# Moving the last step of the first expert layer's gated activation from VectorE to ScalarE and GpSimd, with the state-input products issued one step earlier

A Trainium2 kernel in raw Bass, reviewed for correctness before it was run.

## The reference

~~~python
import numpy as np
import jax
import jax.numpy as jnp
def _softmax(x, axis=-1):
    return jax.nn.softmax(x, axis=axis)
def _gelu(x):
    return jax.nn.gelu(x, approximate=True)
def _silu(x):
    return jax.nn.silu(x)
def _sigmoid(x):
    return jax.nn.sigmoid(x)
def _layernorm(x, axis=-1, eps=1e-05):
    m = jnp.mean(x, axis=axis, keepdims=True)
    v = jnp.var(x, axis=axis, keepdims=True)
    return (x - m) / jnp.sqrt(v + eps)
def _scatter_add(tgt, idx, src, axis=0):
    return tgt.at[idx].add(src)
def _segment_sum(src, seg, n):
    return jax.ops.segment_sum(src, seg, n)
kernel_name = 'mk_xattn_ffn_d2_seqx_r4_0dec0f'
def setup_inputs(seed: int=0):
    np.random.seed(seed)
    _w = jnp.asarray
    def _rec_inputs():
        import jax
        import jax.numpy as jnp
        _rk = jax.random.key(seed)
        x = 7.22e-05 + 1 * jax.random.normal(jax.random.fold_in(_rk, 1), (4, 512, 512), jnp.float32)
        _lenS = 512 - jax.random.randint(jax.random.fold_in(_rk, 7), (4,), 0, max(1, 512 // 4) + 1, jnp.int32)
        _lenS2 = 512 - jax.random.randint(jax.random.fold_in(_rk, 8), (4,), 0, max(1, 512 // 4) + 1, jnp.int32)
        _ctx_1024P = jax.random.normal(jax.random.fold_in(_rk, 11), (4, 16, 256), jnp.float32)
        _ctx_1024c = jax.random.dirichlet(jax.random.fold_in(_rk, 511), 0.3 * jnp.ones((16,), jnp.float32), (4, 512))
        _ctx_1024t = jnp.einsum('bsk,bkd->bsd', _ctx_1024c, _ctx_1024P)
        _ctx_1024t = _ctx_1024t * jax.lax.rsqrt(jnp.mean(jnp.square(_ctx_1024t)) + 1e-12) * 0.953939
        ctx_1024 = 2.81802e-05 + 1.00001 * (_ctx_1024t + 0.3 * jax.random.normal(jax.random.fold_in(_rk, 611), (4, 512, 256), jnp.float32))
        return (x, ctx_1024)
    x, ctx_1024 = _rec_inputs()
    def _L0_xattn_setup():
        import jax, jax.numpy as jnp
        import numpy as np
        key = jax.random.key(seed)
        ks = jax.random.split(key, 6)
        B, L, N, C, D = (8, 128, 512, 256, 128)
        return {'teacher_logits': jax.random.normal(ks[0], (B, L, N), dtype=jnp.float32), 'teacher_features': jax.random.normal(ks[1], (B, N, C), dtype=jnp.float32), 'Wq': jax.random.normal(ks[2], (D, C), dtype=jnp.float32) * (1.0 / np.sqrt(C)), 'bq': jnp.zeros((D,), dtype=jnp.float32), 'Wk': jax.random.normal(ks[3], (D, C), dtype=jnp.float32) * (1.0 / np.sqrt(C)), 'bk': jnp.zeros((D,), dtype=jnp.float32)}
    _L0_xattn_all = _L0_xattn_setup()
    _L0_xattn_in = {k: v for k, v in _L0_xattn_all.items() if k in ('Wq', 'bq', 'Wk', 'bk')}
    del _L0_xattn_all
    def _L0_ffn_setup():
        import jax, jax.numpy as jnp
        import numpy as np
        B, T, D, F, E, K = (2, 256, 512, 192, 16, 2)
        key = jax.random.key(seed)
        k0, k1, k2, k3, k4 = jax.random.split(key, 5)
        scale = 0.02
        return {'x': jax.random.normal(k0, (B, T, D), dtype=jnp.float32), 'router_w': jax.random.normal(k1, (D, E), dtype=jnp.float32) * scale, 'gate_w': jax.random.normal(k2, (E, D, F), dtype=jnp.float32) * scale, 'up_w': jax.random.normal(k3, (E, D, F), dtype=jnp.float32) * scale, 'down_w': jax.random.normal(k4, (E, F, D), dtype=jnp.float32) * scale}
    _L0_ffn_all = _L0_ffn_setup()
    _L0_ffn_in = {k: v for k, v in _L0_ffn_all.items() if k in ('router_w', 'gate_w', 'up_w', 'down_w')}
    del _L0_ffn_all
    def _L1_xattn_setup():
        import jax, jax.numpy as jnp
        import numpy as np
        B_, L_, D_MODEL = (4, 512, 256)
        D_STATE, D_CONV, EXPAND = (16, 4, 2)
        D_INNER = EXPAND * D_MODEL
        DT_RANK = (D_MODEL + 15) // 16
        def silu(x):
            return x * jax.nn.sigmoid(x)
        key = jax.random.key(seed)
        ks = jax.random.split(key, 10)
        f32 = jnp.float32
        hidden_states = jax.random.normal(ks[0], (B_, L_, D_MODEL), dtype=f32)
        z = jax.random.normal(ks[1], (B_, D_INNER, L_), dtype=f32)
        in_proj_w = jax.random.normal(ks[2], (D_INNER, D_MODEL), dtype=f32) * 0.02
        conv_w = jax.random.normal(ks[3], (D_INNER, 1, D_CONV), dtype=f32) * 0.1
        conv_b = jax.random.normal(ks[4], (D_INNER,), dtype=f32) * 0.02
        x_proj_w = jax.random.normal(ks[5], (DT_RANK + 2 * D_STATE, D_INNER), dtype=f32) * 0.02
        dt_proj_w = jax.random.uniform(ks[6], (D_INNER, DT_RANK), dtype=f32, minval=-DT_RANK ** (-0.5), maxval=DT_RANK ** (-0.5))
        dt = jnp.exp(jax.random.uniform(ks[7], (D_INNER,), dtype=f32, minval=np.log(0.001), maxval=np.log(0.1)))
        dt_proj_b = jnp.log(jnp.expm1(dt))
        A_log = jnp.log(jnp.broadcast_to(jnp.arange(1, D_STATE + 1, dtype=f32), (D_INNER, D_STATE)))
        D = jnp.ones((D_INNER,), f32)
        return {'hidden_states': hidden_states, 'z': z, 'in_proj_w': in_proj_w, 'conv_w': conv_w, 'conv_b': conv_b, 'x_proj_w': x_proj_w, 'dt_proj_w': dt_proj_w, 'dt_proj_b': dt_proj_b, 'A_log': A_log, 'D': D}
    _L1_xattn_all = _L1_xattn_setup()
    _L1_xattn_in = {k: v for k, v in _L1_xattn_all.items() if k in ('in_proj_w', 'conv_w', 'conv_b', 'x_proj_w', 'dt_proj_w', 'dt_proj_b', 'A_log', 'D')}
    del _L1_xattn_all
    def _L1_ffn_setup():
        import jax, jax.numpy as jnp
        import numpy as np
        B, S, D = (2, 1024, 512)
        E, DFF = (8, 2048)
        TOP_K = 2
        key = jax.random.key(seed)
        ks = jax.random.split(key, 4)
        scale_in = 1.0 / np.sqrt(D)
        scale_ff = 1.0 / np.sqrt(DFF)
        return {'hidden_states': jax.random.normal(ks[0], (B, S, D), dtype=jnp.float32), 'gate_w': jax.random.normal(ks[1], (E, D), dtype=jnp.float32) * scale_in, 'w1': jax.random.normal(ks[2], (E, D, DFF), dtype=jnp.float32) * scale_in, 'b1': jnp.zeros((E, DFF), dtype=jnp.float32), 'w2': jax.random.normal(ks[3], (E, DFF, D), dtype=jnp.float32) * scale_ff, 'b2': jnp.zeros((E, D), dtype=jnp.float32)}
    _L1_ffn_all = _L1_ffn_setup()
    _L1_ffn_in = {k: v for k, v in _L1_ffn_all.items() if k in ('gate_w', 'w1', 'b1', 'w2', 'b2')}
    del _L1_ffn_all
    return {'x': x, 'ctx_1024': ctx_1024, 'L0_xattn_Wq': _L0_xattn_in['Wq'], 'L0_xattn_bq': _L0_xattn_in['bq'], 'L0_xattn_Wk': _L0_xattn_in['Wk'], 'L0_xattn_bk': _L0_xattn_in['bk'], 'L0_ffn_router_w': _L0_ffn_in['router_w'], 'L0_ffn_gate_w': _L0_ffn_in['gate_w'], 'L0_ffn_up_w': _L0_ffn_in['up_w'], 'L0_ffn_down_w': _L0_ffn_in['down_w'], 'L1_xattn_in_proj_w': _L1_xattn_in['in_proj_w'], 'L1_xattn_conv_w': _L1_xattn_in['conv_w'], 'L1_xattn_conv_b': _L1_xattn_in['conv_b'], 'L1_xattn_x_proj_w': _L1_xattn_in['x_proj_w'], 'L1_xattn_dt_proj_w': _L1_xattn_in['dt_proj_w'], 'L1_xattn_dt_proj_b': _L1_xattn_in['dt_proj_b'], 'L1_xattn_A_log': _L1_xattn_in['A_log'], 'L1_xattn_D': _L1_xattn_in['D'], 'L1_ffn_gate_w': _L1_ffn_in['gate_w'], 'L1_ffn_w1': _L1_ffn_in['w1'], 'L1_ffn_b1': _L1_ffn_in['b1'], 'L1_ffn_w2': _L1_ffn_in['w2'], 'L1_ffn_b2': _L1_ffn_in['b2']}
def reference(x, ctx_1024, L0_xattn_Wq, L0_xattn_bq, L0_xattn_Wk, L0_xattn_bk, L0_ffn_router_w, L0_ffn_gate_w, L0_ffn_up_w, L0_ffn_down_w, L1_xattn_in_proj_w, L1_xattn_conv_w, L1_xattn_conv_b, L1_xattn_x_proj_w, L1_xattn_dt_proj_w, L1_xattn_dt_proj_b, L1_xattn_A_log, L1_xattn_D, L1_ffn_gate_w, L1_ffn_w1, L1_ffn_b1, L1_ffn_w2, L1_ffn_b2):
    import jax
    import jax.numpy as jnp
    def _L0_xattn_ref(teacher_logits, teacher_features, Wq, bq, Wk, bk):
        import jax, jax.numpy as jnp
        import numpy as np
        query = jnp.einsum('bnc,dc->bnd', teacher_features, Wq) + bq
        key = jnp.einsum('bnc,dc->bnd', teacher_features, Wk) + bk
        energy = jnp.einsum('bnd,bmd->bnm', query, key)
        attention = jax.nn.softmax(energy, axis=-1)
        x_m = jnp.einsum('bln,bmn->blm', teacher_logits, attention)
        return x_m
    def _L0_ffn_ref(x, router_w, gate_w, up_w, down_w):
        import jax, jax.numpy as jnp
        import numpy as np
        B, T, D, F, E, K = (2, 256, 512, 192, 16, 2)
        scores = jnp.einsum('btd,de->bte', x, router_w).astype(jnp.float32)
        probs = jax.nn.softmax(scores, axis=-1)
        routing_weights, routing_idx = jax.lax.top_k(probs, K)
        routing_weights = routing_weights / jnp.sum(routing_weights, axis=-1, keepdims=True)
        routing_weights = routing_weights.astype(x.dtype)
        one_hot = jax.nn.one_hot(routing_idx, E, dtype=x.dtype)
        combine = jnp.einsum('btk,btke->bte', routing_weights, one_hot)
        g = jnp.einsum('btd,edf->ebtf', x, gate_w)
        u = jnp.einsum('btd,edf->ebtf', x, up_w)
        h = jax.nn.silu(g) * u
        expert_out = jnp.einsum('ebtf,efd->ebtd', h, down_w)
        out = jnp.einsum('ebtd,bte->btd', expert_out, combine)
        return out
    def _L1_xattn_ref(hidden_states, z, in_proj_w, conv_w, conv_b, x_proj_w, dt_proj_w, dt_proj_b, A_log, D):
        import jax, jax.numpy as jnp
        import numpy as np
        B_, L_, D_MODEL = (4, 512, 256)
        D_STATE, D_CONV, EXPAND = (16, 4, 2)
        D_INNER = EXPAND * D_MODEL
        DT_RANK = (D_MODEL + 15) // 16
        def silu(x):
            return x * jax.nn.sigmoid(x)
        Bsz, L, _ = hidden_states.shape
        d_inner, _, d_conv = conv_w.shape
        dt_rank = dt_proj_w.shape[1]
        d_state = A_log.shape[1]
        x = jnp.einsum('bld,ed->bel', hidden_states, in_proj_w)
        xc = jax.lax.conv_general_dilated(x, conv_w, window_strides=(1,), padding=[(d_conv - 1, 0)], feature_group_count=d_inner, dimension_numbers=('NCH', 'OIH', 'NCH'))
        x = silu(xc + conv_b[None, :, None])
        x_dbl = jnp.einsum('bdl,ed->bel', x, x_proj_w)
        dt_low, Bm, Cm = jnp.split(x_dbl, [dt_rank, dt_rank + d_state], axis=1)
        dt = jnp.einsum('brl,dr->bdl', dt_low, dt_proj_w)
        dt = jax.nn.softplus(dt + dt_proj_b[None, :, None])
        A = -jnp.exp(A_log)
        dt_t = jnp.moveaxis(dt, -1, 0)
        B_t = jnp.moveaxis(Bm, -1, 0)
        C_t = jnp.moveaxis(Cm, -1, 0)
        u_t = jnp.moveaxis(x, -1, 0)
        def step(state, inp):
            d, b, c, u = inp
            dA = jnp.exp(d[..., None] * A)
            state = state * dA + (d * u)[..., None] * b[:, None, :]
            y = jnp.einsum('bdn,bn->bd', state, c)
            return (state, y)
        state0 = jnp.zeros((Bsz, d_inner, d_state), x.dtype)
        _, ys = jax.lax.scan(step, state0, (dt_t, B_t, C_t, u_t))
        y = jnp.moveaxis(ys, 0, 2)
        y = y + D[None, :, None] * x
        y = y * silu(z)
        return jnp.swapaxes(y, 1, 2)
    def _L1_ffn_ref(hidden_states, gate_w, w1, b1, w2, b2):
        import jax, jax.numpy as jnp
        import numpy as np
        B, S, D = (2, 1024, 512)
        E, DFF = (8, 2048)
        TOP_K = 2
        b, s, d = hidden_states.shape
        x = hidden_states.reshape(-1, d)
        router_logits = x @ gate_w.T
        _, sel = jax.lax.top_k(router_logits.sum(axis=0), TOP_K)
        rw = jax.nn.softmax(router_logits[:, sel].astype(jnp.float32), axis=1)
        rw = rw.astype(x.dtype)
        w1s, b1s = (w1[sel], b1[sel])
        w2s, b2s = (w2[sel], b2[sel])
        h = jax.nn.gelu(jnp.einsum('nd,kdf->knf', x, w1s) + b1s[:, None, :])
        y = jnp.einsum('knf,kfd->knd', h, w2s) + b2s[:, None, :]
        out = jnp.einsum('nk,knd->nd', rw, y)
        return out.reshape(b, s, -1)
    x = x + _L0_xattn_ref(_layernorm(x, axis=-1), ctx_1024, L0_xattn_Wq, L0_xattn_bq, L0_xattn_Wk, L0_xattn_bk)
    x = x + _L0_ffn_ref(_layernorm(x, axis=-1), L0_ffn_router_w, L0_ffn_gate_w, L0_ffn_up_w, L0_ffn_down_w)
    x = x + _L1_xattn_ref(ctx_1024, _layernorm(x, axis=-1), L1_xattn_in_proj_w, L1_xattn_conv_w, L1_xattn_conv_b, L1_xattn_x_proj_w, L1_xattn_dt_proj_w, L1_xattn_dt_proj_b, L1_xattn_A_log, L1_xattn_D)
    x = x + _L1_ffn_ref(_layernorm(x, axis=-1), L1_ffn_gate_w, L1_ffn_w1, L1_ffn_b1, L1_ffn_w2, L1_ffn_b2)
    return x
_drawn_inputs = setup_inputs
def setup_inputs(seed=0):
    import zlib
    import numpy as np
    out = dict(_drawn_inputs(seed))
    spreads = {'L0_xattn_bq': (0.0, 0.1),
     'L0_xattn_bk': (0.0, 2.0),
     'L1_xattn_D': (1.0, 0.6),
     'L1_ffn_b1': (0.0, 0.408),
     'L1_ffn_b2': (0.0, 0.279)}
    factors = {'L0_ffn_router_w': 3.497,
     'L0_ffn_gate_w': 3.325,
     'L0_ffn_up_w': 3.277,
     'L0_ffn_down_w': 3.269,
     'L1_xattn_in_proj_w': 3.667,
     'L1_xattn_conv_w': 3.742,
     'L1_xattn_conv_b': 8.0,
     'L1_xattn_x_proj_w': 8.0,
     'L1_xattn_dt_proj_w': 8.0,
     'L1_xattn_dt_proj_b': 8.0,
     'L1_xattn_A_log': 8.0}
    for name, (base, spread) in spreads.items():
        noise = np.random.default_rng([zlib.crc32(name.encode()), seed]).standard_normal(out[name].shape)
        drawn = base * np.exp(spread * noise) if base else spread * noise
        out[name] = jnp.asarray(drawn.astype(out[name].dtype))
    for name, factor in factors.items():
        out[name] = (out[name] * factor).astype(out[name].dtype)
    return out
~~~

## The kernel before

This version passed the check below.

Parts that the change does not touch are left out, as marked.

~~~python
from contextlib import ExitStack, contextmanager
import concourse.bass as bass
from concourse import mybir
ALU = mybir.AluOpType
ACT = mybir.ActivationFunctionType
AX = mybir.AxisListType.X
F32 = mybir.dt.float32
F32R = mybir.dt.float32r
I32 = mybir.dt.int32
U32 = mybir.dt.uint32
ds = bass.ds
P = 128
EPS = 1e-5
TOP = 2
DMA = 16
PAIR = 2
WQ = 4
class Steps:
    def __init__(self, eng, sem):
        self.eng, self.sem, self.n, self.base = eng, sem, 0, 0
    def mark(self, ins):
        ins.then_inc(self.sem, 1)
# ... lines 23 to 36 left out
def build_program(nc, x, ctx, Wq, bq, Wk, bk, router_w, gate_w, up_w, down_w, in_w, conv_w, conv_b,
                  xp_w, dtp_w, dtp_b, A_log, D_skip, gate2_w, w1, b1, w2, b2, out):
    B, L, DM = x.shape
    C = ctx.shape[2]
    CK = C // P
    T = L // P
    NT = B * T
    K = DM // P
    E, _, F = gate_w.shape
    FH = F // 2
    NS = A_log.shape[1]
    DI = in_w.shape[0]
    DC = DI // P
    R = dtp_w.shape[1]
    TAPS = conv_w.shape[2]
    XD = R + 2 * NS
    E2, _, FF = w1.shape
    FT = FF // P
    SLOT_TILES = B * L * TOP // P + E
    SLOTS = SLOT_TILES * P
    NP = NS // PAIR
    UB = DC * NP
    assert UB == 2 * NS
    assert DI == DM == L and SLOT_TILES == (B - 1) * NS and F == 2 * FH and TAPS == 4 and E == NS
    def dram(name, shape):
        return nc.dram_tensor(name, shape, F32, kind="Internal").ap()
# ... lines 63 to 70 left out
    with top:
        def sem(name):
            return top.enter_context(nc.semaphore(name))
        def sb(stack, name, shape, dt=F32):
            return stack.enter_context(nc.sbuf_tensor(name, shape, dt))
        DA = [top.enter_context(nc.psum_tensor(f"decay{i}", [P, PAIR, L], F32)) for i in range(2)]
        PS = [DA[i // 2][:, i % 2, :] for i in range(4)]
        PS += [top.enter_context(nc.psum_tensor(f"bank{i}", [P, 512], F32))[:] for i in range(4, 8)]
        YS, TURN, UP, DOWN = PS[4:8]
# ... lines 80 to 94 left out
        DT = sb(a, "DT", [P, B, DC, L])
        DTU = sb(a, "DTU", [P, B, DC, L])
        U = sb(a, "U", [P, DC, L])
# ... lines 98 to 104 left out
        SC = sb(a, "SC", [P, NT, E])
# ... lines 106 to 111 left out
        XP = sb(s, "XP", [P, DC, L + TAPS - 1])
        XH = sb(s, "XH", [P, DC, L])
        ZZ = sb(s, "ZZ", [P, DC, L])
        ND = sb(s, "ND", [P, DC, L])
        RL = sb(s, "RL", [P, DC, L])
# ... lines 117 to 132 left out
        QKT = sb(q, "QKT", [P, 2, L])
        XNT = sb(q, "XNT", [P, K, L])
        ATT = sb(q, "ATT", [P, K, L])
        PR = sb(q, "PR", [P, T, L])
        X1A = sb(q, "X1A", [P, T, DM])
        XN1 = sb(q, "XN1", [P, T, DM])
        XN = sb(q, "XN", [P, T, DM])
        XB = sb(q, "XB", [P, T, DM])
# ... lines 141 to 147 left out
        S = [sb(m, f"S{j}", [P, PAIR, L]) for j in range(NP)]
        Bb = [sb(m, f"Bb{j}", [P, PAIR, L]) for j in range(NP)]
        Cb = [sb(m, f"Cb{j}", [P, PAIR, L]) for j in range(NP)]
        r = ExitStack()
        tri = sb(r, "tri", [P, P])
        M8 = sb(r, "M8", [P, NT, 8])
        I8 = sb(r, "I8", [P, NT, 8], U32)
        IF = sb(r, "IF", [P, TOP, NT])
        OH = sb(r, "OH", [P, TOP, NT, E])
        MM = sb(r, "MM", [P, NT, E])
        PX = sb(r, "PX", [P, NT + 1, E])
        PO = sb(r, "PO", [P, NT, E])
        PSEL = sb(r, "PSEL", [P, TOP, NT, E])
# ... lines 161 to 182 left out
        WGU = [sb(f, f"WGU{i}", [P, 2, K, F]) for i in range(2)]
        WD = [sb(f, f"WD{i}", [FH, 2, DM]) for i in range(2)]
        XG = [sb(f, f"XG{i}", [P, DM]) for i in range(2)]
        XGT = [sb(f, f"XGT{i}", [P, K, P]) for i in range(2)]
        gcol = [sb(f, f"gcol{i}", [P, 1], I32) for i in range(2)]
        TG = [sb(f, f"TG{i}", [P, F]) for i in range(2)]
        HH = [sb(f, f"HH{i}", [P, F]) for i in range(2)]
        HT = [sb(f, f"HT{i}", [FH, 2, P]) for i in range(2)]
        YT = sb(f, "YT", [P, DM])
# ... lines 192 to 199 left out
        ZN = sb(g, "ZN", [P, T, DM])
        ZT = sb(g, "ZT", [P, T, DM])
# ... lines 202 to 222 left out
        HF = [sb(h, f"HF{i}", [P, L]) for i in range(2)]
        HFH = [sb(h, f"HFH{i}", [P, L], F32R) for i in range(2)]
        HFL = [sb(h, f"HFL{i}", [P, L], F32R) for i in range(2)]
        O = sb(h, "O", [P, T, DM])
# ... lines 227 to 229 left out
        XS = sb(h, "XS", [P, K // 2, L])
        XSH = [sb(h, f"XSH{i}", [P, K, L], F32R) for i in range(2)]
        XSL = [sb(h, f"XSL{i}", [P, K, L], F32R) for i in range(2)]
# ... lines 233 to 284 left out
        slots_ready = sem("slots_ready")
        bb_loaded = [sem(f"bb_loaded{j}") for j in range(NP)]
        cb_loaded = [sem(f"cb_loaded{j}") for j in range(NP)]
        ul_loaded = sem("ul_loaded")
        da_ready = sem("da_ready")
# ... lines 290 to 295 left out
        gu_loaded = [sem(f"gu_loaded{i}") for i in range(2)]
        wd_loaded = [sem(f"wd_loaded{i}") for i in range(2)]
        gcol_ready = sem("gcol_ready")
        xg_loaded = [sem(f"xg_loaded{i}") for i in range(2)]
        xgt_ready = sem("xgt_ready")
        xgt_copied = sem("xgt_copied")
        up_ready = sem("up_ready")
        tg_ready = sem("tg_ready")
        gg_ready = sem("gg_ready")
        hh_ready = sem("hh_ready")
        ht_ready = sem("ht_ready")
        ht_copied = sem("ht_copied")
        down_ready = sem("down_ready")
        yt_ready = sem("yt_ready")
        yt_stored = sem("yt_stored")
        x1_loaded = sem("x1_loaded")
        pcol_ready = sem("pcol_ready")
        y_loaded = [sem(f"y{k}_loaded") for k in range(TOP)]
        part_ready = sem("part_ready")
        x2_ready = sem("x2_ready")
        var2_ready = sem("var2_ready")
        rstd2_ready = sem("rstd2_ready")
        var3_ready = sem("var3_ready")
        rstd3_ready = sem("rstd3_ready")
        zn_ready = sem("zn_ready")
        zt_ready = sem("zt_ready")
        gated = sem("gated")
        gt_ready = sem("gt_ready")
        x3_ready = sem("x3_ready")
        x3_stored = sem("x3_stored")
        xn3_ready = sem("xn3_ready")
        t3_ready = sem("t3_ready")
        t3_copied = sem("t3_copied")
        xt3_stored = sem("xt3_stored")
        lg_ready = sem("lg_ready")
        lg_copied = sem("lg_copied")
        tsum_ready = sem("tsum_ready")
        lsum_ready = sem("lsum_ready")
        lidx_ready = sem("lidx_ready")
        lme_ready = sem("lme_ready")
        lexp_ready = sem("lexp_ready")
        rwf_ready = sem("rwf_ready")
        w1_loaded = [sem(f"w1_loaded{i}") for i in range(WQ)]
        w2_loaded = [sem(f"w2_loaded{i}") for i in range(WQ)]
        b1_loaded = sem("b1_loaded")
        b1_t = sem("b1_t")
        b1_ready = sem("b1_ready")
        xs_loaded = sem("xs_loaded")
        xs_split = sem("xs_split")
        w1h_ready = sem("w1h_ready")
        w1l_ready = sem("w1l_ready")
        w2h_ready = sem("w2h_ready")
        w2l_ready = sem("w2l_ready")
        xsh_ready = sem("xsh_ready")
        hfh_ready = sem("hfh_ready")
# ... lines 351 to 359 left out
        def wait_apart(eng, sem_, value):
            if not isinstance(value, int):
                reg = wait_regs.setdefault(eng.engine, None) or eng.alloc_register(f"wait_value_{len(wait_regs)}")
                wait_regs[eng.engine] = reg
# ... lines 364 to 379 left out
        NAT_LOADS, SMALL_LOADS = 3, 11
        block = top.enter_context(nc.Block())
        @block.sync
        def _(sp):
# ... lines 384 to 399 left out
            def load_x(b):
                sp.dma_start(XB[:], x[ds(b, 1)].rearrange("b (t p) d -> p (b t) d", p=P)).then_inc(xb_loaded, DMA)
            def sequence_transfers(b, last):
                sp.wait_ge(u_ready, b + 1)
                sp.dma_start(u_dram[ds(b, 1)].rearrange("b p f -> (b p) f"),
                             U[:].rearrange("p c l -> p (c l)")).then_inc(u_spilled, DMA)
                sp.wait_ge(x1_ready, (b + 1) * T)
                if not last:
                    load_x(b + 1)
                sp.dma_start(x1_dram[ds(b * T, T)].rearrange("t p d -> p t d"), X1A[:]).then_inc(x1_stored, DMA)
# ... lines 410 to 420 left out
            def load_b(b, j):
                if not isinstance(b, int) or b:
                    sp.wait_ge(dbu_ready, b * UB + (j + 1 - NP))
                sp.dma_start(Bb[j][:], bc_dram[ds(b, 1), j * PAIR:(j + 1) * PAIR, :].to_broadcast([P, PAIR, L])
                             ).then_inc(bb_loaded[j], DMA)
            def load_c(b, j):
                if not isinstance(b, int) or b:
                    sp.wait_ge(hc_ready, b * UB + (j + 1 - NP))
                sp.dma_start(Cb[j][:], bc_dram[ds(b, 1), NS + j * PAIR:NS + (j + 1) * PAIR, :].to_broadcast([P, PAIR, L])
                             ).then_inc(cb_loaded[j], DMA)
# ... lines 431 to 447 left out
            sp.wait_ge(score_copied, B)
            for j in range(NP):
                load_b(0, j)
                load_c(0, j)
            load_u(0)
            sp.wait_ge(tex_ready, 1)
            sp.wait_ge(slots_ready, 1)
            def mixture_steps(b, last):
                for n in range(NS):
                    if n + 1 < NS:
                        load_expert(b * NS - NS, n + 1)
                    elif not last:
                        load_expert(b * NS, 0)
                    if n == 0:
                        load_b(b, NP - 2)
                        load_b(b, NP - 1)
                    if n < 3:
                        load_c(b, 2 * n + 2)
                        load_c(b, 2 * n + 3)
                    if n == 2:
                        sp.wait_ge(s_summed, b * UB)
                        load_u(b)
                    if n >= NS - 3 and not last:
                        load_b(b + 1, 2 * (n - NS + 3))
                        load_b(b + 1, 2 * (n - NS + 3) + 1)
                    if n == NS - 1 and not last:
                        load_c(b + 1, 0)
                        load_c(b + 1, 1)
            load_expert(0, 0)
            for j in range(NP - 2):
                load_b(1, j)
            load_c(1, 0)
# ... lines 480 to 515 left out
            FQ = FF // WQ
# ... lines 517 to 547 left out
        def _(pool):
# ... lines 549 to 575 left out
            pool.iota(iota_j[:], pattern=[[1, SLOT_TILES]], base=0, channel_multiplier=0,
                      allow_small_or_imprecise_dtypes=True).then_inc(const_ready, 1)
            pool.iota(tokid[:], pattern=[[P, NT]], base=0, channel_multiplier=1,
                      allow_small_or_imprecise_dtypes=True).then_inc(const_ready, 1)
            pool.iota(iota_r[:], pattern=[[1, P]], base=0, channel_multiplier=0,
                      allow_small_or_imprecise_dtypes=True).then_inc(const_ready, 1)
            def dbu(b, c, j):
                u = c * NP + j
                if c == 0:
                    wait_apart(pool, bb_loaded[j], b * DMA + DMA)
                    if not isinstance(b, int):
                        pool.wait_ge(const_ready, 2)
                if not isinstance(b, int) or b or c:
                    wait_apart(pool, s_summed, b * UB + (u + 1 - NP))
                pool.tensor_tensor(S[j][:], DTU[:, ds(b, 1), c, :].to_broadcast([P, PAIR, L]), Bb[j][:],
                                   ALU.mult).then_inc(dbu_ready, 1)
            def gather(j0, n):
                j = j0 + n
                pool.wait_ge(xgt_ready, j + 1)
                pool.tensor_copy(gcol[n % 2][:], slot_tok[:, ds(j, 1)]).then_inc(gcol_ready, 1)
                wait_apart(pool, gcol_ready, j + 1)
                pool.indirect_dma_start(out=XG[n % 2][:], out_offset=None, in_=xn_dram,
                                        in_offset=bass.IndirectOffsetOnAxis(ap=gcol[n % 2][:, 0:1], axis=0)
                                        ).then_inc(xg_loaded[n % 2], DMA)
            for c in range(DC):
                for j in range(NP):
                    dbu(0, c, j)
            def mixture_steps(b, last):
                for n in range(NS):
                    for u in (2 * n, 2 * n + 1):
                        dbu(b, u // NP, u % NP)
                    if n + 2 < NS:
                        gather(b * NS - NS, n + 2)
                    elif not last:
                        gather(b * NS, n + 2 - NS)
            pool.wait_ge(slots_ready, 1)
            gather(0, 0)
            gather(0, 1)
            with pool.Fori(1, B - 1) as b:
                mixture_steps(b, False)
            mixture_steps(B - 1, True)
            def gather_y(b, k, y, count):
                pool.tensor_copy(pcol[k][:], pos[:, k, ds(b * T, T)]).then_inc(pcol_ready, 1)
                wait_apart(pool, pcol_ready, count)
                for t in range(T):
                    pool.indirect_dma_start(
                        out=y[:, t, :], out_offset=None, in_=y_dram,
                        in_offset=bass.IndirectOffsetOnAxis(ap=pcol[k][:, t:t + 1], axis=0)).then_inc(y_loaded[k], DMA)
            def rstd_of_z(b):
                pool.wait_ge(var2_ready, b + 1)
                pool.tensor_tensor(rstd[:], vare[:], minus_half[:], ALU.pow).then_inc(rstd2_ready, 1)
            def combine_pool(b, ahead):
                if ahead > 1:
                    pool.wait_ge(part_ready, (b + 2) * T)
                    gather_y(b + 2, 0, Y1, b * TOP + (2 * TOP + 1))
                pool.wait_ge(var3_ready, b + 1)
                pool.tensor_tensor(norm3[3][:], norm3[2][:], minus_half[:], ALU.pow).then_inc(rstd3_ready, 1)
                if ahead > 0:
                    rstd_of_z(b + 1)
                if ahead > 1:
                    pool.wait_ge(x2_ready, (b + 2) * T)
                    gather_y(b + 2, 1, Y2, b * TOP + (2 * TOP + 2))
            pool.wait_ge(yt_stored, SLOT_TILES * DMA + DMA)
            pool.wait_ge(y_ready, B * DC)
            gather_y(0, 0, Y1, 1)
            gather_y(0, 1, Y2, 2)
# ... lines 642 to 663 left out
        def _(act):
# ... lines 665 to 675 left out
            def copy_t(count, dst, i):
                act.wait_ge(t_ready, count)
                act.copy(dst, PS[4 + i % 2][:].rearrange("p (k c) -> p k c", k=K)).then_inc(t_copied, 1)
            def sequence_act(b, last):
                act.wait_ge(qk_ready, b + 1)
                for w in range(2):
# ... lines 682 to 703 left out
                act.wait_ge(abs_ready, b * DC + DC)
                act.activation(ZZ[:], ZZ[:], ACT.Exp, scale=-1.0).then_inc(z_ready, 1)
                wait_apart(act, score_ready, b + 1)
                act.copy(SC[:, ds(b * T, T), :], PS[6][:, 0:T * E].rearrange("p (t e) -> p t e", t=T)
                         ).then_inc(score_copied, 1)
                act.wait_ge(w_ready, b * 2 + 2)
                act.activation(ZZ[:], XH[:], ACT.Ln).then_inc(ln_ready, 1)
                if not last:
                    copy_xin(b + 1)
            act.wait_ge(const_ready, 5)
            copy_xin(0)
            with act.Fori(0, B - 1) as b:
                sequence_act(b, False)
            sequence_act(B - 1, True)
            act.wait_ge(diff_ready, 1)
            act.activation(ex[:], diff[:], ACT.Exp).then_inc(ex_ready, 1)
            def decay(b, u):
                c, j = u // NP, u % NP
                if not isinstance(b, int) or b or u >= 2:
                    act.wait_ge(hc_ready, b * UB + (u - 1))
                act.copy(DA[j % 2][:, :, 0:1], zero[:])
                for i in range(PAIR):
                    ins = act.activation(
                        DA[j % 2][:, i, 1:], DT[:, ds(b, 1), c, 1:].rearrange("p b l -> p (b l)"),
                        ACT.Exp, scale=negA[:, c, j * PAIR + i:j * PAIR + i + 1])
                ins.then_inc(da_ready, 1)
            def copy_xg(j0, n):
                j = j0 + n
                act.wait_ge(xgt_ready, j + 3)
                act.copy(XGT[n % 2][:], TURN[:].rearrange("p (k t) -> p k t", k=K)).then_inc(xgt_copied, 1)
            def tanh_g(j0, n):
                act.wait_ge(up_ready, j0 + (n + 3))
                act.activation(TG[n % 2][:], UP[:, 0:F], ACT.Tanh, scale=0.5).then_inc(tg_ready, 1)
            def copy_ht(j0, n):
                act.wait_ge(ht_ready, j0 + (n + 1))
                act.copy(HT[n % 2][:], TURN[0:FH, 0:2 * P].rearrange("p (k t) -> p k t", k=2)).then_inc(ht_copied, 1)
            def copy_y(j0, n):
                j = j0 + n
                act.wait_ge(down_ready, j + 3)
                act.wait_ge(yt_stored, j * DMA + DMA)
                act.copy(YT[:], DOWN[:]).then_inc(yt_ready, 1)
            def store_y(j0, n):
                j = j0 + n
                act.wait_ge(yt_ready, j + 2)
                act.dma_start(y_dram[ds(j * P, P), :], YT[:]).then_inc(yt_stored, DMA)
            def scale_u(b, c):
                if c == 0:
                    act.wait_ge(ul_loaded, b * DMA + DMA)
                act.activation(U[:, c, :], U[:, c, :], ACT.Copy, scale=skip[:, c:c + 1]).then_inc(us_ready, 1)
            def take_y(b, c):
                wait_apart(act, s_summed, b * UB + (c + 1) * NP)
                act.copy(DTU[:, ds(b, 1), c, :].rearrange("p b l -> p (b l)"), YS[:]).then_inc(y_ready, 1)
            act.wait_ge(dt_ready, B)
            for u in range(UB):
                decay(0, u)
                if u % NP == NP // 2:
                    scale_u(0, u // NP)
                if u % NP == 3 and u > NP:
                    take_y(0, u // NP - 1)
            act.wait_ge(slots_ready, 1)
            act.sem_inc(yt_ready, 1)
            act.sem_inc(yt_stored, DMA)
            def mixture_steps(b, last):
                j0 = b * NS - NS
                for n in range(NS):
                    decay(b, 2 * n + 1)
                    copy_ht(j0, n)
                    if n == 1:
                        take_y(b - 1, DC - 1)
                    elif n % (NP // 2) == 1:
                        take_y(b, n // (NP // 2) - 1)
                    if 3 <= n < 3 + DC:
                        scale_u(b, n - 3)
# ... lines 777 to 779 left out
                    if n + 1 < NS:
                        tanh_g(j0, n + 1)
                        decay(b, 2 * n + 2)
                    elif not last:
                        tanh_g(j0 + NS, 0)
                        decay(b + 1, 0)
                    if n + 2 < NS:
                        copy_xg(j0, n + 2)
                    elif not last:
                        copy_xg(j0 + NS, n + 2 - NS)
                copy_y(j0, NS - 1)
# ... lines 791 to 851 left out
        def _(dve):
            step = Steps(dve, dve_step)
            dve.wait_ge(small_loaded, SMALL_LOADS * DMA)
            def layernorm(src, dst, count, ready, got, done):
# ... lines 856 to 866 left out
                for t in range(T):
                    ins = dve.tensor_scalar(dst[:, t, :], src[:, t, :], mv[:, t, 0:1], rstd[:, t:t + 1],
                                            ALU.subtract, ALU.mult)
                ins.then_inc(done, 1)
            def layernorm_x(b):
                dve.wait_ge(xb_loaded, b * DMA + DMA)
                layernorm(XB, XN, b * 2 + 1, var_ready, rstd_ready, xn_ready)
            def softmax(b):
                def row_max(t):
                    dve.wait_ge(e_ready, b * T + (t + 1))
                    step.mark(dve.tensor_reduce(nmax[:, t:t + 1], PS[6 + t % 2][:], AX, ALU.max))
                    step.wait()
                    dve.tensor_scalar(nneg[:, t:t + 1], nmax[:, t:t + 1], -1.0, None, ALU.mult).then_inc(nneg_ready, 1)
                def normalize(t):
                    dve.wait_ge(exp_ready, b * T + (t + 1))
                    step.mark(dve.reciprocal(rinv[:, t:t + 1], rsum[:, t:t + 1]))
                    step.wait()
                    dve.tensor_scalar(PR[:, t, :], PR[:, t, :], rinv[:, t:t + 1], None, ALU.mult).then_inc(p_ready, 1)
                row_max(0)
                row_max(1)
# ... lines 887 to 890 left out
            def convolve(b):
                for c in range(DC):
                    dve.wait_ge(xp_ready, b * DC + (c + 1))
                    step.mark(dve.tensor_scalar(XH[:, c, :], XP[:, c, TAPS - 1:], convW[:, c, TAPS - 1:TAPS],
                                                convB[:, c:c + 1], ALU.mult, ALU.add))
                for j in range(TAPS - 1):
                    for c in range(DC):
                        if c == 0:
                            step.wait()
                        ins = dve.scalar_tensor_tensor(XH[:, c, :], XP[:, c, j:j + L], convW[:, c, j:j + 1],
                                                       XH[:, c, :], ALU.mult, ALU.add)
                        if j < TAPS - 2:
                            step.mark(ins)
# ... lines 904 to 908 left out
            def softplus(b):
# ... lines 910 to 919 left out
                step.wait()
                dve.tensor_tensor(dtu, dt, U[:], ALU.mult).then_inc(dt_ready, 1)
            def sequence_dve(b, last):
                softmax(b)
                convolve(b)
# ... lines 925 to 931 left out
                positive_part(b)
                if not last:
                    layernorm_x(b + 1)
                softplus(b)
# ... lines 936 to 966 left out
            do(dve.reciprocal(rwt[:, 0, :], den[:]))
            do(dve.tensor_tensor(rwt[:, 1, :], ex[:], rwt[:, 0, :], ALU.mult))
            dve.wait_ge(rank_ready, 1)
            do(dve.memset(PX[:, 0, :], 0.0))
            totals = DOWN[:, 0:NT * E].rearrange("p (t e) -> p t e", t=NT)
            for t in range(NT):
                do(dve.tensor_tensor(PX[:, t + 1, :], PX[:, t, :], totals[:, t, :], ALU.add))
            do(dve.tensor_tensor(PO[:], PX[:, 0:NT, :], UP[:, 0:NT * E].rearrange("p (t e) -> p t e", t=NT), ALU.add))
            do(dve.tensor_scalar(cnt[:], PX[:, NT, :], (P - 1) / 2, 1 / P, ALU.add, ALU.mult))
            do(dve.tensor_copy(cnti[:], cnt[:]))
            do(dve.tensor_copy(tiles[:], cnti[:]))
            do(dve.tensor_tensor_scan(incl[:], ones[:, 0:E], tiles[:], 0.0, ALU.mult, ALU.add))
            do(dve.tensor_tensor(off[:], incl[:], tiles[:], ALU.subtract))
            do(dve.tensor_scalar(off[:], off[:], float(P), None, ALU.mult))
            do(dve.tensor_tensor(PO[:], PO[:], off[:].rearrange("p (o e) -> p o e", o=1).to_broadcast([P, NT, E]), ALU.add))
            for k in range(TOP):
                ins = dve.tensor_tensor(PSEL[:, k], OH[:, k], PO[:], ALU.mult)
            do(ins)
            for k in range(TOP):
# ... lines 986 to 994 left out
            dve.tensor_copy(tile_exp[:], texf[:]).then_inc(tex_ready, 1)
            do(dve.tensor_scalar(jq[:], posf[:], -(P - 1) / 2, 1 / P, ALU.add, ALU.mult))
            do(dve.tensor_copy(jqi[:], jq[:]))
            do(dve.tensor_copy(jf[:], jqi[:]))
            do(dve.scalar_tensor_tensor(rf[:], jf[:], -float(P), posf[:], ALU.mult, ALU.add))
            dve.tensor_tensor(row_hot[:], iota_r[:].rearrange("p (o c) -> p o c", o=1).to_broadcast([P, TOP * NT, P]),
                              rf[:].rearrange("p k (t o) -> p (k t) o", o=1).to_broadcast([P, TOP * NT, P]),
                              ALU.is_equal).then_inc(hot_ready, 1)
            for k in range(TOP):
                ins = dve.tensor_tensor(
                    tile_hot[:, k], iota_j[:].rearrange("p (o j) -> p o j", o=1).to_broadcast([P, NT, SLOT_TILES]),
                    jf[:, k, :].rearrange("p (t o) -> p t o", o=1).to_broadcast([P, NT, SLOT_TILES]), ALU.is_equal)
            do(ins)
            for k in range(TOP):
                dve.tensor_tensor(
                    tile_hot[:, k], tile_hot[:, k], tokid[:].rearrange("p (t o) -> p t o", o=1).to_broadcast([P, NT, SLOT_TILES]),
                    ALU.mult).then_inc(hot_ready, 1)
            def scan(b, u):
                j = u % NP
                dve.wait_ge(da_ready, b * UB + (u + 1))
                dve.wait_ge(dbu_ready, b * UB + (u + 1))
                flat = DA[j % 2][:].rearrange("p i l -> p (i l)")
                dve.tensor_tensor_scan(flat, flat, S[j][:].rearrange("p i l -> p (i l)"), 0.0,
                                       ALU.mult, ALU.add).then_inc(scan_done, 1)
            def read_out(b, u):
                j = u % NP
                if u < NP:
                    dve.wait_ge(cb_loaded[j], b * DMA + DMA)
                dve.wait_ge(scan_done, b * UB + (u + 1))
                dve.tensor_tensor(S[j][:], DA[j % 2][:], Cb[j][:], ALU.mult).then_inc(hc_ready, 1)
            def gate_h(j0, n):
                dve.wait_ge(tg_ready, j0 + (n + 1))
                dve.scalar_tensor_tensor(TG[n % 2][:], TG[n % 2][:], 1.0, UP[:, 0:F], ALU.add,
                                         ALU.mult).then_inc(gg_ready, 1)
            def finish_h(j0, n):
                dve.wait_ge(gg_ready, j0 + (n + 1))
                dve.scalar_tensor_tensor(HH[n % 2][:], TG[n % 2][:], 0.5, UP[:, F:2 * F], ALU.mult,
                                         ALU.mult).then_inc(hh_ready, 1)
            for u in range(UB):
                scan(0, u)
                read_out(0, u)
                if u == 1:
                    dve.wait_ge(slots_summed, 1)
                    dve.tensor_copy(slot_tok[:], TURN[:, 0:SLOT_TILES]).then_inc(slots_ready, 1)
            def mixture_steps(b, last):
                j0 = b * NS - NS
                for n in range(NS):
                    scan(b, 2 * n)
                    read_out(b, 2 * n)
                    scan(b, 2 * n + 1)
                    if n + 1 < NS:
                        gate_h(j0, n + 1)
                    elif not last:
                        gate_h(j0 + NS, 0)
                    read_out(b, 2 * n + 1)
                    if n + 1 < NS:
                        finish_h(j0, n + 1)
                    elif not last:
                        finish_h(j0 + NS, 0)
            gate_h(0, 0)
            finish_h(0, 0)
            with dve.Fori(1, B - 1) as b:
                mixture_steps(b, False)
            mixture_steps(B - 1, True)
            def statistics(src, norm, ready):
                stats, mv, vare, _ = norm
                for t in range(T):
                    ins = dve.bn_stats(stats[:, t, :], src[:, t, :])
                step.mark(ins)
                step.wait(apart=wait_apart)
                for t in range(T):
                    ins = dve.bn_aggr(mv[:, t, :], stats[:, t, :])
                step.mark(ins)
                step.wait()
                dve.tensor_scalar(vare[:].rearrange("p (t o) -> p t o", o=1), mv[:, :, 1:2], EPS, None,
                                  ALU.add).then_inc(ready, 1)
            def normalized(dst, src, norm, got, count, done):
                _, mv, _, rstd = norm
                dve.wait_ge(got, count)
                for t in range(T):
                    dve.tensor_scalar(dst[:, t, :], src[:, t, :], mv[:, t, 0:1], rstd[:, t:t + 1],
                                      ALU.subtract, ALU.mult).then_inc(done, 1)
            def add_first(b):
                dve.wait_ge(x1_loaded, b * DMA + DMA)
                dve.wait_ge(y_loaded[0], b * (T * DMA) + T * DMA)
                for t in range(T):
                    dve.scalar_tensor_tensor(X1[:, t, :], Y1[:, t, :], rwt[:, 0, ds(b * T + t, 1)], X1[:, t, :],
                                             ALU.mult, ALU.add).then_inc(part_ready, 1)
            def add_second(b):
                dve.wait_ge(y_loaded[1], b * (T * DMA) + T * DMA)
                for t in range(T):
                    dve.wait_ge(part_ready, b * T + (t + 1))
                    dve.scalar_tensor_tensor(X2[:, t, :], Y2[:, t, :], rwt[:, 1, ds(b * T + t, 1)], X1[:, t, :],
                                             ALU.mult, ALU.add).then_inc(x2_ready, 1)
                dve.wait_ge(x2_ready, b * T + T)
                statistics(X2, norm, var2_ready)
            def combine(b, ahead):
                dve.wait_ge(x3_stored, b * DMA + DMA)
                for t in range(T):
                    dve.wait_ge(gt_ready, b * T + (t + 1))
                    dve.tensor_tensor(X3[:, t, :].rearrange("p (c d) -> p c d", c=DC),
                                      PS[t][:].rearrange("p (c d) -> p c d", c=DC),
                                      DTU[:, ds(b, 1), :, t * P:(t + 1) * P].rearrange("p b c d -> p (b c) d"),
                                      ALU.mult).then_inc(gated, 1)
                for t in range(T):
                    dve.wait_ge(gated, b * T + (t + 1))
# ... lines 1101 to 1131 left out
            for k in range(TOP):
                ins = dve.tensor_tensor(ltmp[:, k], logits[:], loh[:, k:k + 1, :].to_broadcast([P, NT, E2]), ALU.mult)
            do(ins)
            for k in range(TOP):
# ... lines 1136 to 1143 left out
            dve.tensor_tensor(rwf[:], lsel[:], lme[:].rearrange("p (o t) -> p o t", o=1).to_broadcast([P, TOP, NT]),
                              ALU.mult).then_inc(rwf_ready, 1)
            dve.sem_inc(y2_added, 1)
            def split_x(tb, i):
# ... lines 1148 to 1156 left out
            for tb in range(B):
                with dve.Fori(0, TOP) as e:
# ... lines 1159 to 1169 left out
                    for t in range(T):
                        w = rwf[:, ds(e, 1), tb * T + t:tb * T + t + 1].rearrange("p e t -> p (e t)")
                        dve.scalar_tensor_tensor(O[:, t, :], b2b[:, ds(e, 1), :].rearrange("p e d -> p (e d)"), w,
                                                 O[:, t, :], ALU.mult, ALU.add).then_inc(ob_ready, 1)
                    dve.wait_ge(down2_done, it + (FT + 2))
                    for t in range(T):
                        w = rwf[:, ds(e, 1), tb * T + t:tb * T + t + 1].rearrange("p e t -> p (e t)")
                        dve.wait_ge(ob_ready, e * T + (tb * (TOP * T) + t + 1))
                        ins = dve.scalar_tensor_tensor(O[:, t, :], PS[t][:], w, O[:, t, :], ALU.mult, ALU.add)
                    ins.then_inc(y2_added, 1)
                    dve.wait_ge(y2_added, e + (tb * TOP + 2))
        @block.tensor
        def _(pe):
# ... lines 1183 to 1202 left out
            def four_transposes(src, i, count):
                for k in range(K):
                    ins = pe.transpose(PS[4 + i % 2][:, k * P:(k + 1) * P], src[:, k * P:(k + 1) * P], ident[:])
                ins.then_inc(count, 1)
            def sequence_pe(b, last):
                for w in range(2):
                    for k in range(CK):
# ... lines 1210 to 1257 left out
                pe.wait_ge(abs_ready, b * DC + DC)
                if not last:
                    in_proj(b + 1)
                pe.wait_ge(score_copied, b + 1)
# ... lines 1262 to 1266 left out
            pe.wait_ge(const_ready, 6)
            pe.matmul(UP[:, 0:NT * E], tri[:], MM[:].rearrange("p t e -> p (t e)"), start=True, stop=True)
            pe.matmul(DOWN[:, 0:NT * E], ones[:], MM[:].rearrange("p t e -> p (t e)"), start=True,
                      stop=True).then_inc(rank_ready, 1)
# ... lines 1271 to 1279 left out
            def add_states(b, u):
                c, j = u // NP, u % NP
                pe.wait_ge(hc_ready, b * UB + (u + 1))
                if j == 0 and not (isinstance(b, int) and b * DC + c == 0):
                    pe.wait_ge(y_ready, b * DC + c)
                for i in range(PAIR):
                    for t in range(T):
                        ins = pe.matmul(YS[:, t * P:(t + 1) * P], S[j][:, i, t * P:(t + 1) * P], ident[:],
                                        start=(j + i + t == 0), stop=False, is_transpose=True, skip_group_check=True)
                if j == NP - 1:
                    pe.wait_ge(us_ready, b * DC + c + 1)
                    for t in range(T):
# ... lines 1292 to 1294 left out
            def turn_x(j0, n):
                xg = XG[n % 2][:].rearrange("p (q k) -> p k q", k=K)
                pe.wait_ge(xg_loaded[n % 2], block_of(j0, DMA) + (n // 2 + 1) * DMA)
                if isinstance(j0, int) and j0 + n == 1:
                    pe.wait_ge(xgt_copied, 1)
                elif not (isinstance(j0, int) and j0 + n == 0):
                    pe.wait_ge(ht_copied, j0 + (n - 1))
                for k in range(K):
                    ins = pe.transpose(TURN[:, k * P:(k + 1) * P], xg[:, k, :], ident[:])
                ins.then_inc(xgt_ready, 1)
            def up(j0, n):
                pe.wait_ge(xgt_copied, j0 + (n + 1))
                pe.wait_ge(gu_loaded[n % 2], block_of(j0, 2 * DMA) + (n // 2 + 1) * 2 * DMA)
                for k in range(K):
                    ins = pe.matmul(UP[:, 0:2 * F].rearrange("p (g f) -> p g f", g=2), XGT[n % 2][:, k, :],
                                    WGU[n % 2][:, :, k, :], start=(k == 0), stop=(k == K - 1))
                ins.then_inc(up_ready, 1)
            def turn_h(j0, n, last):
                hh = HH[n % 2][:].rearrange("p (q k) -> p k q", k=2)
                pe.wait_ge(hh_ready, j0 + (n + 1))
                if not last:
                    pe.wait_ge(xgt_copied, j0 + (n + 2))
# ... lines 1317 to 1326 left out
            def block_of(j0, per):
                return j0 * (per // 2)
            def mixture_steps(b, last):
                j0 = b * NS - NS
                for n in range(NS):
# ... lines 1332 to 1426 left out
_INS = ['x', 'ctx_1024', 'L0_xattn_Wq', 'L0_xattn_bq', 'L0_xattn_Wk', 'L0_xattn_bk', 'L0_ffn_router_w',
# ... lines 1428 to 1430 left out
def kernel(**inputs):
# ... lines 1432 to 1437 left out
    for name in _INS:
        a = _np.ascontiguousarray(inputs[name])
        arrays[f"in_{name}"] = a
        args.append(nc.dram_tensor(f"in_{name}", a.shape, _mybir.dt.from_np(a.dtype), kind="ExternalInput").ap())
    args.append(nc.dram_tensor("out_x", inputs["x"].shape, _mybir.dt.float32, kind="ExternalOutput").ap())
# ... lines 1443 to 1446 left out
~~~

## The change

The change takes work off VectorE in the loop that interleaves the state-space scan with the first mixture-of-experts layer. ScalarE, after its tanh over the gate half of `UP`, also copies the up half into `HH` scaled by 0.5. GpSimd then forms `HH = TG * HH` in SBUF in place of VectorE's `finish_h`. GpSimd now issues the `dbu` products two units ahead, so that its new wait on the gate does not delay the scans.

~~~diff
--- before.py
+++ after.py
@@ -319,8 +319,9 @@
         rstd3_ready = sem("rstd3_ready")
         zn_ready = sem("zn_ready")
         zt_ready = sem("zt_ready")
         gated = sem("gated")
+        uh_ready = sem("uh_ready")
         gt_ready = sem("gt_ready")
         x3_ready = sem("x3_ready")
         x3_stored = sem("x3_stored")
         xn3_ready = sem("xn3_ready")
@@ -599,19 +600,34 @@
                                         ).then_inc(xg_loaded[n % 2], DMA)
             for c in range(DC):
                 for j in range(NP):
                     dbu(0, c, j)
+            def finish_h(j0, n):
+                pool.wait_ge(uh_ready, j0 + (n + 1))
+                pool.wait_ge(gg_ready, j0 + (n + 1))
+                pool.tensor_tensor(HH[n % 2][:], TG[n % 2][:], HH[n % 2][:], ALU.mult).then_inc(hh_ready, 1)
             def mixture_steps(b, last):
+                j0 = b * NS - NS
                 for n in range(NS):
-                    for u in (2 * n, 2 * n + 1):
-                        dbu(b, u // NP, u % NP)
+                    for u in (2 * n + 2, 2 * n + 3):
+                        if u < UB:
+                            dbu(b, u // NP, u % NP)
+                        elif not last:
+                            dbu(b + 1, 0, u - UB)
+                    if n + 1 < NS:
+                        finish_h(j0, n + 1)
+                    elif not last:
+                        finish_h(j0 + NS, 0)
                     if n + 2 < NS:
                         gather(b * NS - NS, n + 2)
                     elif not last:
                         gather(b * NS, n + 2 - NS)
             pool.wait_ge(slots_ready, 1)
             gather(0, 0)
             gather(0, 1)
+            dbu(1, 0, 0)
+            dbu(1, 0, 1)
+            finish_h(0, 0)
             with pool.Fori(1, B - 1) as b:
                 mixture_steps(b, False)
             mixture_steps(B - 1, True)
             def gather_y(b, k, y, count):
@@ -733,8 +749,9 @@
                 act.copy(XGT[n % 2][:], TURN[:].rearrange("p (k t) -> p k t", k=K)).then_inc(xgt_copied, 1)
             def tanh_g(j0, n):
                 act.wait_ge(up_ready, j0 + (n + 3))
                 act.activation(TG[n % 2][:], UP[:, 0:F], ACT.Tanh, scale=0.5).then_inc(tg_ready, 1)
+                act.activation(HH[n % 2][:], UP[:, F:2 * F], ACT.Copy, scale=0.5).then_inc(uh_ready, 1)
             def copy_ht(j0, n):
                 act.wait_ge(ht_ready, j0 + (n + 1))
                 act.copy(HT[n % 2][:], TURN[0:FH, 0:2 * P].rearrange("p (k t) -> p k t", k=2)).then_inc(ht_copied, 1)
             def copy_y(j0, n):
@@ -1025,12 +1042,8 @@
             def gate_h(j0, n):
                 dve.wait_ge(tg_ready, j0 + (n + 1))
                 dve.scalar_tensor_tensor(TG[n % 2][:], TG[n % 2][:], 1.0, UP[:, 0:F], ALU.add,
                                          ALU.mult).then_inc(gg_ready, 1)
-            def finish_h(j0, n):
-                dve.wait_ge(gg_ready, j0 + (n + 1))
-                dve.scalar_tensor_tensor(HH[n % 2][:], TG[n % 2][:], 0.5, UP[:, F:2 * F], ALU.mult,
-                                         ALU.mult).then_inc(hh_ready, 1)
             for u in range(UB):
                 scan(0, u)
                 read_out(0, u)
                 if u == 1:
@@ -1046,14 +1059,9 @@
                         gate_h(j0, n + 1)
                     elif not last:
                         gate_h(j0 + NS, 0)
                     read_out(b, 2 * n + 1)
-                    if n + 1 < NS:
-                        finish_h(j0, n + 1)
-                    elif not last:
-                        finish_h(j0 + NS, 0)
             gate_h(0, 0)
-            finish_h(0, 0)
             with dve.Fori(1, B - 1) as b:
                 mixture_steps(b, False)
             mixture_steps(B - 1, True)
             def statistics(src, norm, ready):
~~~

## The check

The check is the build for the chip, then a run in the instruction-level simulator with its race detector on. The run must end, and the outputs must be finite and agree with the reference within bounds. The ways it can end:

A. it passes
B. a data race: two accesses to the same memory (SBUF, PSUM or DRAM) that nothing orders, a PSUM bank conflict among them
C. a semaphore race: a wait that different increments can meet, or an increment or clear that is not ordered with a wait and can change what the wait sees
D. deadlock or hang: instructions wait on each other for ever, whether the build finds the cycle, the simulator stops, or the run times out
E. NaN or inf turns up in an output or on the way
F. wrong values: finite, but they differ from the reference by more than the check allows
G. a read of memory that was never written or still holds another tile's data, or an access out of bounds
H. the build refuses the kernel: no space, an operand or instruction that the hardware rules do not allow, or a check of the builder such as low-precision accumulation
I. the chip stops the program with an error

## The review, before the run

**PSUM bank `UP` (least trusted).** `up` fills columns 0 to 383 of one 2 KiB bank on all 128 partitions.

- ScalarE runs the tanh over `UP[:, 0:F]` with `.then_inc(tg_ready, 1)`. It then runs the new `act.activation(HH[n % 2][:], UP[:, F:2 * F], ACT.Copy, scale=0.5).then_inc(uh_ready, 1)`.
- VectorE's `gate_h` waits only on `tg_ready >= j0 + (n + 1)`, which the tanh alone raises. It then reads `UP[:, 0:F]`.
- Nothing on VectorE waits on `uh_ready`; only GpSimd does. ScalarE does not wait on `gg_ready` before its copy.
- So the ScalarE read of columns 192..383 and the VectorE read of columns 0..191 are unordered, in the same bank and the same four quadrants, for each of 48 tiles.

The bytes are disjoint and both accesses are reads, so an ordinary race rule would let them by. The Trainium skill (PSUM — Partial Sum Buffer) says two engines on one bank and quadrant collide even when both read, and even at disjoint columns. The old code had no such pair: `tg_ready` ordered the tanh before `gate_h`, and VectorE itself read the up half. Raising `tg_ready` on the second activation would close the gap. The open question is whether the detector counts read against read.

**`UP` against the next `up`.** `up(n+1)` waits on `xgt_copied >= j0 + n + 2`. ScalarE raises that in `copy_xg(n+1)`, after `tanh_g(n)` and the new copy in its order. The `gate_h(n)` read reaches PE through `gg_ready`, GpSimd and `hh_ready`, which `turn_h(n)` waits on. Safe if `turn_h(n)` precedes `up(n+1)`, as the old version also needed.

**`HH`.** ScalarE writes it, GpSimd rewrites it in place after `uh_ready`, and PE reads it after `hh_ready`. ScalarE's reuse for tile n follows `copy_ht(n-2)`, which waited for `turn_h(n-2)`. Safe.

**`TG`.** The last reader is now GpSimd. ScalarE's write for n+2 follows `copy_ht(n)`, hence `turn_h(n)`, `hh_ready` and `finish_h(n)`. Safe.

**Semaphore counts.** `uh_ready`, `gg_ready` and `hh_ready` each rise once per tile, 48 in all. One engine raises each, and the waits use `j0 + n + 1`. The call before the loop covers tile 0, each trip covers n+1, and the last trip stops at 15. Safe.

**`dbu` shift.** Units 0 and 1 of b=1 are issued before the loop. Step n issues 2n+2 and 2n+3; step 15 issues units 0 and 1 of b+1 unless last. Each of the 32 units per batch is issued once and in order, so `dbu_ready` values keep their meaning. `S[j]` is still guarded by `s_summed >= b*UB + u + 1 - NP`.

- `dbu(1,0,0)` needs `s_summed` 25, from batch 0, and `bb_loaded[0]` 32, prefetched after `load_expert(0, 0)`.
- `dbu(b+1,0,0)` at step 15 needs the load issued at SP step 13, which needs `dbu_ready` 32b+25, reached at GpSimd step 11.

**Deadlock.** `finish_h(n+1)` needs `up(n+1)` and `gate_h(n+1)`. The latter follows `scan(2n+1)`, whose product was issued one GpSimd step before. `gather(n+2)` now sits behind `finish_h(n+1)`, so PE must issue `up(n+1)` before `turn_x(n+2)`. The PE step body is not shown. ScalarE's order, `tanh_g(n+1)` then `copy_xg(n+2)`, and the wait of `turn_x(n+2)` on `copy_ht(n)` both suggest that order. This is a small remaining risk.

**Legality and numerics.** GpSimd touches only SBUF. Multiplying by 0.5 is an exact scaling here, so moving it does not change the product. Shapes are [P, F] fp32 throughout, and every byte is written before it is read. The two register waits in a row in `finish_h` match the pattern in `scan` and `turn_h`. Safe.

**SBUF reuse after the loop.** Tile 47's `finish_h` precedes its `turn_h` and `yt_stored`, which `gather_y` waits for. The SP waits are hidden.

A 0.33, B 0.55, C 0.01, D 0.06, E 0.005, F 0.015, G 0.005, H 0.02, I 0.005
Forecast: B

## The result

The version failed with a data race.

~~~text
PsumBankConflict: PSUM bank conflict (core 0): DVE READ(bank6) and the earlier Activation READ(bank6) both use PSUM bank 6, partitions 0-31, and nothing orders them: the earlier instruction is Activation instruction #247 and engine DVE is only synchronized with Activation instructions through #246. Two engines may not access one 2048-byte PSUM bank within the same 32-partition quadrant at the same time, reads included and whether or not their bytes overlap (here partitions 0-127 on Activation and 0-127 on DVE): the bank is one single-ported RAM per partition and the hardware does not arbitrate. On trn2 the NEFF runs to completion and NRT reports TRAINIUM_NC_ERROR_TYPE_PSUM_COLLISION (NRT_EXEC_COMPLETED_WITH_ERR, code 1004), a colliding read can return corrupted data and a colliding Activation or DVE write is mostly dropped; measured for every pairing of a PE write, an Activation read or write and a DVE read or write in one block, clean across quadrants and across banks. Order the two with a semaphore wait, or put them on different banks. (neuron-cc's scheduler fences such pairs, in a pass concourse does not run; Tile serializes the accesses to each PSUM bank.)
Prior Instruction I-2875 : ACT Activation out=[dt.float32@HH0_set:[[192, 128], [1, 192]]] in=[dt.float32@bank6_set+192:[[512, 128], [1, 192]], 0, 0.5, 0] func=ActivationFunctionType.Copy  update:S[uh_ready]++1
Current Instruction I-5067 : DVE TensorScalarPtr wait:S[tg_ready]>=1 out=[dt.float32@TG0_set:[[192, 128], [1, 192]]] in=[dt.float32@TG0_set:[[192, 128], [1, 192]], 1, dt.float32@bank6_set:[[512, 128], [1, 192]]] op0=AluOpType.add reverse0=False op1=AluOpType.mult reverse1=False apply_transpose=False is_tensor_scalar_addr=False is_scalar_tensor_tensor=True is_tensor_tensor_scan=False negate_second_output=False  update:S[gg_ready]++1
~~~

## The repair

A later version passed the same check. Against the failing version:

~~~diff
--- before.py
+++ after.py
@@ -743,20 +743,20 @@
                         DA[j % 2][:, i, 1:], DT[:, ds(b, 1), c, 1:].rearrange("p b l -> p (b l)"),
                         ACT.Exp, scale=negA[:, c, j * PAIR + i:j * PAIR + i + 1])
                 ins.then_inc(da_ready, 1)
             def copy_xg(j0, n):
                 j = j0 + n
                 act.wait_ge(xgt_ready, j + 3)
                 act.copy(XGT[n % 2][:], TURN[:].rearrange("p (k t) -> p k t", k=K)).then_inc(xgt_copied, 1)
             def tanh_g(j0, n):
                 act.wait_ge(up_ready, j0 + (n + 3))
+                act.activation(HH[n % 2][:], UP[:, F:2 * F], ACT.Copy, scale=0.5).then_inc(uh_ready, 1)
                 act.activation(TG[n % 2][:], UP[:, 0:F], ACT.Tanh, scale=0.5).then_inc(tg_ready, 1)
-                act.activation(HH[n % 2][:], UP[:, F:2 * F], ACT.Copy, scale=0.5).then_inc(uh_ready, 1)
             def copy_ht(j0, n):
                 act.wait_ge(ht_ready, j0 + (n + 1))
                 act.copy(HT[n % 2][:], TURN[0:FH, 0:2 * P].rearrange("p (k t) -> p k t", k=2)).then_inc(ht_copied, 1)
             def copy_y(j0, n):
                 j = j0 + n
                 act.wait_ge(down_ready, j + 3)
                 act.wait_ge(yt_stored, j * DMA + DMA)
                 act.copy(YT[:], DOWN[:]).then_inc(yt_ready, 1)
             def store_y(j0, n):
~~~

## Why

`PS` entries 4 to 7 are whole banks and `YS, TURN, UP, DOWN = PS[4:8]`, so `UP` is bank 6. The gate half, columns 0 to 191, and the up half, columns 192 to 383, therefore share one 2 KiB bank on all 128 partitions.

The change leaves two ScalarE instructions in `tanh_g` that read this bank. The first is the tanh over `UP[:, 0:F]`, which carries `.then_inc(tg_ready, 1)`. The second is the new `act.activation(HH[n % 2][:], UP[:, F:2 * F], ACT.Copy, scale=0.5).then_inc(uh_ready, 1)`.

VectorE's `gate_h` still begins with `dve.wait_ge(tg_ready, j0 + (n + 1))` and then reads `UP[:, 0:F]`. That wait is met when the tanh completes. The copy comes later in ScalarE's order, so the wait says nothing about it. The copy raises only `uh_ready`, and only GpSimd's `finish_h` waits on that. ScalarE does not wait for `gg_ready` before the copy either. From the tanh's increment on, the two reads of bank 6 may run side by side.

The message fits piece by piece:

- The earlier instruction is the Copy: its input is `bank6_set+192`, its output `HH0_set`, its update `uh_ready`.
- The current one is `gate_h`, with `wait:S[tg_ready]>=1`. From `j0 + (n + 1) = 1`, this is `gate_h(0, 0)`, before VectorE's loop.
- VectorE is synchronized with ScalarE "only … through #246" and the Copy is #247. This is one instruction short, because the increment sits on the tanh just in front of the Copy.

The bytes are disjoint and both accesses are reads. The rule is per bank and quadrant, "reads included and whether or not their bytes overlap". Before the change the same wait was enough, because the tanh was ScalarE's only read of `UP` for that tile. VectorE read the up half itself, in its own `finish_h`.

The repair only exchanges the two activations. The copy is now first and the tanh with `tg_ready` last. ScalarE runs its instructions in order, so the increment that releases `gate_h` follows both reads of bank 6. The same wait now covers the whole of ScalarE's use of the bank for that tile. This is a cure, since the overlap itself is ruled out. The price is that `tg_ready` rises later by the length of the copy.

Nothing else differs between the failing and the passing version. The earlier `dbu` calls, the move of `finish_h` to GpSimd, the `uh_ready` counts and the in-place product in `HH` all stayed as they were and passed. They play no part in the fault. The passing run also answers, for this check, the doubts about deadlock and about the order of `turn_h` and `up` on PE, whose step body is left out of the listing.

Keeping the old order and raising `tg_ready` on the copy instead should order the same pair; GpSimd's wait on `uh_ready` would then need another source, or could rest on `gg_ready`, which follows `tg_ready`. Not run.

The evidence does not settle whether the two reads overlapped in time in this run. The check objects to the missing order, at the first pair it met. By the code every one of the 48 tiles had the same gap.

## On a chip

Yes, whenever the two reads meet in time: the Trainium skill (PSUM — Partial Sum Buffer) reports that overlapping ScalarE and VectorE reads of one bank and quadrant raised `PSUM_COLLISION` on every execute measured, disjoint columns included. The run ends with status 1004, and colliding readers mostly get wrong data, here in `TG` or `HH`. Whether the timing of this kernel makes them meet on a given tile is not run.

## The review in hindsight

The forecast was right in letter and in cause. The step that decided it was to ask, for the new read of the bank, which wait covers it: "Nothing on VectorE waits on `uh_ready`; only GpSimd does." Together with the observation that the tanh alone raises `tg_ready`, this is the pair the tool named.

The real flaw is in the weighing. The review wrote "The open question is whether the detector counts read against read" and left 0.33 on a pass. The PSUM rule it had just cited says that two reads collide even at disjoint columns, and the list of outcomes puts a PSUM bank conflict under data races. With no ordering edge found, little room remained for a pass.

Its suggested fix, raising `tg_ready` on the second activation, orders the same pair as the repair but does not say what then raises `uh_ready`.

## What to carry to other kernels

When an instruction that reads a PSUM bank is added after one that already signals a semaphore, check every engine released by that semaphore: the signal covers nothing that stands after the instruction that carries it. Count accesses by bank and 32-partition quadrant, not by bytes, and count read against read between ScalarE and VectorE. When one engine reads a bank several times before handing it on, put the hand-over signal on the last of those reads.
